# Forward pass of a multi-layer attention network over 2048 tokens

A Trainium2 kernel in Tile, and a series of changes to it. Each change is traced through the code, then its result is given.

The kernel carries 2048 tokens of width 128 through several layers, with the residual held in `xs`. Layer 1 attention runs in 40 units, one for each query block of `QB` and head pair; for each unit `u_max` multiplies queries by key chunks on TensorE and reduces them on VectorE, and `u_maxend` sends the resulting per-query shift by DMA to row 64 of `q2t[u % 2][0]` and row 0 of `q2t[u % 2][1]`. The loop of `l1_attn` takes 16 key tiles per unit: two matmuls accumulate into one PSUM tile, the second of them through `k2t`, whose row of ones adds the shift, and ScalarE then applies `Exp`. The list `MP` and the counter `mdone` set how far the maxima run ahead of that loop. Tile derives the waits for data from the order in which the code reads and writes each tile.

## The inputs

The reference program's inputs, by name, type and shape:

~~~text
L0_attn_x: float32 [1, 2048, 128]
L0_attn_Wqkv: float32 [384, 128]
L0_attn_bqkv: float32 [384]
L0_attn_Wo: float32 [128, 128]
L0_attn_bo: float32 [128]
L0_ffn_w1: float32 [128, 512]
L0_ffn_b1: float32 [512]
L0_ffn_w2: float32 [512, 128]
L0_ffn_b2: float32 [128]
L1_attn_Wq: float32 [128, 16, 64]
L1_attn_bq: float32 [16, 64]
L1_attn_Wk: float32 [128, 16, 64]
L1_attn_bk: float32 [16, 64]
L1_attn_Wv: float32 [128, 16, 64]
L1_attn_bv: float32 [16, 64]
L1_attn_Wo: float32 [16, 64, 128]
L1_attn_bo: float32 [128]
L1_ffn_w_gate: int32 [384, 128]
L1_ffn_w_up: int32 [384, 128]
L1_ffn_w_down: int32 [128, 384]
L2_attn_Wp: float32 [128, 128]
L2_attn_bp: float32 [128]
L2_attn_Wq: float32 [128, 128]
L2_attn_bq: float32 [128]
L2_attn_Wk: float32 [128, 128]
L2_attn_bk: float32 [128]
L2_attn_Wv: float32 [128, 128]
L2_attn_bv: float32 [128]
L2_attn_Wo: float32 [128, 128]
L2_attn_bo: float32 [128]
L2_ffn_router_w: float32 [128, 8]
L2_ffn_router_b: float32 [8]
L2_ffn_expert_w: float32 [8, 128, 128]
L2_ffn_expert_b: float32 [8, 128]
L3_attn_Wk: float32 [32, 128]
L3_attn_Wv: float32 [32, 128]
L3_attn_Wq: float32 [32, 128]
L3_attn_Wo: float32 [128, 32]
L3_attn_ckw: float32 [32, 4]
L3_attn_ckb: float32 [32]
L3_attn_cvw: float32 [32, 4]
L3_attn_cvb: float32 [32]
L3_attn_cqw: float32 [32, 4]
L3_attn_cqb: float32 [32]
L3_attn_mW1: float32 [32, 32]
L3_attn_mW2: float32 [32, 32]
L3_attn_aW: float32 [32, 128]
L3_attn_ab: float32 [32]
L3_attn_eW: float32 [32, 128]
L3_attn_eb: float32 [32]
L3_attn_tW: float32 [32, 128]
L3_attn_tb: float32 [32]
L3_attn_norm_g: float32 [128]
L3_attn_gW: float32 [128, 128]
L3_attn_gb: float32 [128]
L3_ffn_gate_w: float32 [8, 128]
L3_ffn_gate_b: float32 [8]
L3_ffn_w1: float32 [8, 128, 176]
L3_ffn_b1: float32 [8, 176]
L3_ffn_w3: float32 [8, 128, 176]
L3_ffn_b3: float32 [8, 176]
L3_ffn_w2: float32 [8, 176, 128]
L3_ffn_b2: float32 [8, 128]
L3_ffn_sw1: float32 [128, 176]
L3_ffn_sb1: float32 [176]
L3_ffn_sw3: float32 [128, 176]
L3_ffn_sb3: float32 [176]
L3_ffn_sw2: float32 [176, 128]
L3_ffn_sb2: float32 [128]
~~~

## The kernel

This version passes the check below. Parts that the changes do not touch are left out, as marked.

~~~python
import math
from contextlib import ExitStack
import concourse.bass as bass
import concourse.tile as tile
from concourse import mybir
from concourse.masks import make_identity
from concourse._compat import with_exitstack
F32 = mybir.dt.float32
F32R = mybir.dt.float32r
BF16 = mybir.dt.bfloat16
I32 = mybir.dt.int32
AF = mybir.ActivationFunctionType
ALU = mybir.AluOpType
AX = mybir.AxisListType
PSUM = bass.MemoryType.PSUM
DRAM = bass.MemoryType.DRAM
S = 2048
D = 128
NT = S // 128
H0, HD0 = 16, 8
H1, HD1 = 16, 64
NP1 = H1 // 2
# ... lines 23 to 25 left out
CH = 64
NCH = S // CH
ATANH = (1.0000000039388743, 0.3333315796754013, 0.20012426861749952, 0.13980709417165652, 0.14087328632693624)
WCH, WD, WC, WB, WA, WE = 0.7, 0.7, 0.7, 0.7, 0.7, 0.4
def _pack_layout(items):
    off, at = {}, 0
    for name, width in items:
        off[name] = (at, width)
        at += width
    return off, at
PA_ITEMS = [("wq", 128), ("wk", 128), ("bq", 1), ("bk", 1), ("wv", 128), ("wo", 128), ("w1", 512), ("w2", 512),
            ("b1", 4)]
PB_ITEMS = [("wk", 1024), ("wv", 1024)]
PC_ITEMS = [("wq", 1024), ("wo", 1024), ("bq", 8), ("bk", 8), ("bv", 8), ("bo", 1),
# ... lines 40 to 45 left out
PD_ITEMS = [("wo3", 128), ("m1t", 32), ("m2t", 32), ("m2", 32)]
PR_ITEMS = [("bo2", 128), ("rb", 8), ("gb", 8), ("ng", 128), ("gb3", 128)]
PR0_ITEMS = [("bv0", 128), ("bo0", 128), ("b2", 128)]
PA, NA = _pack_layout(PA_ITEMS)
PB, NB = _pack_layout(PB_ITEMS)
PC, NC_ = _pack_layout(PC_ITEMS)
PD, ND = _pack_layout(PD_ITEMS)
PR, NR = _pack_layout(PR_ITEMS)
PR0, NR0 = _pack_layout(PR0_ITEMS)
def run_all(g):
    for _ in g:
        pass
@with_exitstack
def body(ctx: ExitStack, tc: tile.TileContext, x, pa, pb, pc, pi, pd, pr, pr0, pe, pw, out, stop=99):
    nc = tc.nc
    cst = ctx.enter_context(tc.tile_pool(name="cst", bufs=1))
    dram = ctx.enter_context(tc.tile_pool(name="dram", bufs=1, space=DRAM))
    psx = ExitStack()
    PS = {}
    def psum_pools(st, mx, bg, ch):
        psx.close()
        PS["st"] = psx.enter_context(tc.tile_pool(name=f"ps_st{st}", bufs=st, space=PSUM, reuse_waits="tile"))
        PS["mx"] = psx.enter_context(tc.tile_pool(name=f"ps_mx{mx}", bufs=mx, space=PSUM, reuse_waits="tile"))
        if ch:
            PS["ch"] = psx.enter_context(tc.tile_pool(name="ps_ch", bufs=ch, space=PSUM, reuse_waits="tile"))
        if bg:
            PS["bg"] = psx.enter_context(tc.tile_pool(name=f"ps_bg{bg}", bufs=bg, space=PSUM, reuse_waits="tile"))
    psum_pools(3, 5, 0, 0)
    sm = ctx.enter_context(tc.tile_pool(name="sm", bufs=3))
    tp = ctx.enter_context(tc.tile_pool(name="tp", bufs=2))
    pp = ctx.enter_context(tc.tile_pool(name="pp", bufs=7))
    cur = [None]
    ring = {}
    def mi():
        return PS[ring.get(cur[0], "mx")].tile([128, 512], F32, name="mi", tag="mi")
    def amx():
        return PS["mx"].tile([128, 512], F32, name="mi", tag="mi")
    def mm(o, lhsT, rhs, start=True, stop=True, **kw):
        return nc.tensor.matmul(o, lhsT, rhs, start=start, stop=stop, **kw)
    ident = cst.tile([128, 128], F32, name="ident")
    make_identity(nc, ident)
    mhalf = cst.tile([128, 4], F32, name="mhalf")
    nc.vector.memset(mhalf, -0.5)
    xs = cst.tile([128, NT, 128], F32, name="xs")
    xv = x.rearrange("(c p) d -> p c d", p=128)
    prs = cst.tile([128, NR], F32, name="prs")
    mid = ctx.enter_context(tc.tile_pool(name="mid", bufs=1))
    pcs = mid.tile([128, NC_], F32, name="pcs")
    wi = mid.tile([128, 1152], F32, name="wi")
    ones = mid.tile([128, 32], F32, name="ones")
    bq8 = mid.tile([128, 8], F32, name="bq8")
    bo1 = mid.tile([128, 1], F32, name="bo1")
    kmp = ctx.enter_context(tc.tile_pool(name="kmp", bufs=3))
    l1x = ctx.enter_context(tc.tile_pool(name="l1x", bufs=2))
    l1q = ctx.enter_context(tc.tile_pool(name="l1q", bufs=6))
    e0ctx = ExitStack()
    e0 = e0ctx.enter_context(tc.tile_pool(name="e0", bufs=1, side="right"))
    e0w = e0ctx.enter_context(tc.tile_pool(name="e0w", bufs=2, side="right"))
    pas = e0.tile([128, NA], F32, name="pas")
    pr0s = e0.tile([128, NR0], F32, name="pr0s")
    pbs = e0.tile([128, NB], F32, name="pbs")
# ... lines 107 to 111 left out
    def C(n, i=0, w=None):
        o, ww = PC[n]
        return pcs[:, o + i:o + i + (w or ww)]
    def A(n, i=0, w=None):
        o, ww = PA[n]
        return pas[:, o + i:o + i + (w or ww)]
    def R0(n):
        o, w = PR0[n]
        return pr0s[:, o:o + w]
    def R(n):
        o, w = PR[n]
        return prs[:, o:o + w]
    def ln_norm(c0, n):
        mv = sm.tile([128, 4, 2], F32, name="mv", tag="mv")
        for i in range(n):
            st = sm.tile([128, 6], F32, name="bst", tag="bst")
            nc.vector.bn_stats(st, xs[:, c0 + i, :])
            nc.vector.bn_aggr(mv[:, i, :], st)
        ve = sm.tile([128, 4], F32, name="ve", tag="ve")
        nc.vector.tensor_scalar(ve[:, :n], mv[:, :n, 1], 1e-5, None, ALU.add)
        rs = sm.tile([128, 4], F32, name="rs", tag="rs")
        nc.gpsimd.tensor_tensor(rs[:, :n], ve[:, :n], mhalf[:, :n], ALU.pow)
        xn = tp.tile([128, 2, 128], F32, name="xn2", tag="xn2", bufs=4)
        for i in range(n):
            nc.vector.tensor_scalar(xn[:, i, :], xs[:, c0 + i, :], mv[:, i, 0:1], rs[:, i:i + 1],
                                    ALU.subtract, ALU.mult)
        return xn
    def ln_T(c0, n, dst):
        ln_tr(ln_norm(c0, n), n, dst)
    def ln_tr(xn, n, dst):
        t = mi()
        for i in range(n):
            nc.tensor.transpose(t[:, i * 128:(i + 1) * 128], xn[:, i, :], ident)
        nc.scalar.copy(dst, t[:, :n * 128])
    def add_sT(f, c0, n):
        t = mi()
        for i in range(n):
            nc.tensor.transpose(t[:, i * 128:(i + 1) * 128], f[:, i * 128:(i + 1) * 128], ident)
        nc.vector.tensor_tensor(xs[:, c0:c0 + n, :], xs[:, c0:c0 + n, :],
                                t[:, :n * 128].rearrange("p (c d) -> p c d", d=128), ALU.add)
    kad = dram.tile([H1, 128, S], F32, name="kad")
    vd = dram.tile([NP1, 128, NT, 128], F32, name="vd")
    xnd = dram.tile([128, S], F32, name="xnd")
    QB = [(0, 512, 512), (512, 384, 388), (896, 512, 512), (1408, 384, 384), (1792, 256, 256)]
    EXTRA = (1792, 2047)
    units = [(qb, p) for qb in range(len(QB)) for p in range(NP1)]
    qhh, qfs, kmx, mx1 = {}, {}, {}, {}
    slot2 = [0]
    xq = {}
    def u_qprep(u):
        qb, p = units[u]
        t0, tn, n = QB[qb]
        if p == 0:
            xq[qb] = l1x.tile([128, 512], F32, name="xq", tag="xq", bufs=1)
            if n != tn:
                nc.gpsimd.memset(xq[qb][:, tn:], 0.0)
                for i, t in enumerate(EXTRA):
                    nc.sync.dma_start(xq[qb][:, tn + i:tn + i + 1], xnd[:, t:t + 1])
            nc.sync.dma_start(xq[qb][:, :tn], xnd[:, t0:t0 + tn])
        n = 128 * -(-n // 128)
        ps = mi()
        mm(ps[:, :n], C("wq", p * 128, 128), xq[qb][:, :n])
        qf = l1x.tile([128, 512], F32, name="qf", tag="qf")
        nc.scalar.activation(qf[:, :n], ps[:, :n], AF.Identity, bias=bq8[:, p:p + 1], scale=0.125)
        qa = l1q.tile([128, 512], F32R, name="qh", tag="qh")
        qb_ = l1q.tile([128, 512], F32R, name="qh", tag="qh")
        nc.scalar.copy(qa[0:64, :n], qf[0:64, :n])
        nc.scalar.copy(qa[64:128, :n], qf[0:64, :n])
        nc.scalar.copy(qb_[0:64, :n], qf[64:128, :n])
        nc.scalar.copy(qb_[64:128, :n], qf[64:128, :n])
        qhh[u] = (qa, qb_)
        qfs[u] = qf
    def u_qlow(u):
        n = QB[units[u][0]][2]
        qa, qb_ = qhh[u]
        qf = qfs.pop(u)
        nc.vector.tensor_tensor(q2t[u % 2][0][0:64, :n], qf[0:64, :n], qa[0:64, :n].bitcast(F32), ALU.subtract)
        nc.vector.tensor_tensor(q2t[u % 2][1][64:128, :n], qf[64:128, :n], qb_[64:128, :n].bitcast(F32),
                                ALU.subtract)
    def u_loadm(u, c):
        _, p = units[u]
        t = kmp.tile([128, 512], F32R, name="km", tag="km")
        cs = slice(c * 512, (c + 1) * 512)
        nc.sync.dma_start(t[0:64, :].bitcast(F32), kad[2 * p, 0:64, cs])
        nc.sync.dma_start(t[64:128, :].bitcast(F32), kad[2 * p + 1, 64:128, cs])
        kmx[(u, c)] = t
    def u_max(u, i):
        qb, p = units[u]
        nq = -(-QB[qb][2] // 128)
        c, qt = divmod(i, nq)
        if i == 0:
            mx1[u] = sm.tile([128, 2, 4, 4], F32, name="mx1", tag="mx1")
        for e in range(2):
            ps = amx()
            rows = slice(64 * e, 64 * e + 64)
            mm(ps, qhh[u][e][rows, qt * 128:(qt + 1) * 128], kmx[(u, c)][rows, :])
            nc.vector.tensor_reduce(mx1[u][:, e, qt, c:c + 1], ps, AX.X, ALU.max)
    def u_maxend(u):
        qb, p = units[u]
        nq = -(-QB[qb][2] // 128)
        m = sm.tile([128, 2, 4], F32, name="m1", tag="m1")
        nc.vector.tensor_reduce(m[:, :, :nq], mx1.pop(u)[:, :, :nq, :], AX.X, ALU.max)
        t = amx()
        mb = sm.tile([4, 2, 128], F32R, name="mb1", tag="mb1", bufs=2)
# ... lines 216 to 218 left out
        for e, row in ((0, 64), (1, 0)):
            nc.sync.dma_start(
                q2t[u % 2][e][row:row + 1, :nq * 128].bitcast(F32).rearrange("o (j t) -> o j t", t=128),
                mb[:nq, e, :].bitcast(F32))
    def pairs(u):
        return 4 * -(-QB[units[u][0]][2] // 128)
    MP = [(u, i) for u in range(2) for i in range(pairs(u) * 3 // 4)]
    EARLY = len(MP)
    MP += [(u, i) for u in range(2) for i in range(pairs(u) * 3 // 4, pairs(u))]
    MP += [(u, i) for u in range(2, len(units)) for i in range(pairs(u))]
    MC = []
    for u, i in MP:
        c = (u, i * 4 // pairs(u))
        if c not in MC:
            MC.append(c)
    mdone, mcl = [0], [0]
    mleft = {u: pairs(u) for u in range(len(units))}
    def max_upto(n, ahead=8):
        n = min(n, len(MP))
        while mdone[0] < n:
            u, i = MP[mdone[0]]
            u2, i2 = MP[min(mdone[0] + ahead, len(MP) - 1)]
            upto = MC.index((u2, i2 * 4 // pairs(u2)))
            while mcl[0] <= upto:
                if MC[mcl[0]][1] == 3 and not keys_done:
                    break
                u_loadm(*MC[mcl[0]])
                mcl[0] += 1
            if i == 0 and u < 2:
                u_qprep(u)
            u_max(u, i)
            mdone[0] += 1
            mleft[u] -= 1
            if mleft[u] == 0:
                u_maxend(u)
    keys_done = []
    l0ctx = ExitStack()
    l0 = l0ctx.enter_context(tc.tile_pool(name="l0", bufs=1))
    l0w = l0ctx.enter_context(tc.tile_pool(name="l0w", bufs=2))
    qd = dram.tile([16, 6, 8, S], BF16, name="qd")
    kd = dram.tile([16, 6, 8, S], BF16, name="kd")
    PARTS = {"q": ((0, 3, 5), (1, 4), (2,)), "k": ((0, 1, 2), (3, 4), (5,))}
    NKQ = 3
    kop = [l0.tile([128, S], BF16, name=f"kop{i}") for i in range(NKQ)]
    qop = [l0.tile([128, S], BF16, name=f"qop{i}") for i in range(NKQ)]
    vop = [l0.tile([128, 16, 32], F32, name=f"vop{i}") for i in range(NKQ)]
    xnT = l0.tile([128, S], F32, name="xnT")
    def l0_clear(i):
        if i == 0:
            for t in (kop[i], qop[i]):
                nc.scalar.mul(t, mhalf[:, 0:1].to_broadcast([128, S]), 0.0)
        else:
            nc.gpsimd.memset(kop[i].bitcast(F32), 0.0)
            nc.gpsimd.memset(qop[i].bitcast(F32), 0.0)
        nc.gpsimd.memset(kop[i][96:98, :], 1.0)
        nc.gpsimd.memset(vop[i], 0.0)
        nc.gpsimd.memset(vop[i][:, :, 8:9], 1.0)
    def l0_qk(c0, n):
        w = n * 128
        cols = slice(c0 * 128, c0 * 128 + w)
        ln_T(c0, n, xnT[:, cols])
        for wn, bi, dst, parts in (("wq", "bq", qd, PARTS["q"]), ("wk", "bk", kd, PARTS["k"])):
            ps = mi()
            mm(ps[:, :w], A(wn), xnT[:, cols])
            f = e0w.tile([128, 256], F32, name="qkf", tag="qkf")
            nc.scalar.activation(f[:, :w], ps[:, :w], AF.Identity, bias=A(bi))
            pc3 = e0w.tile([128, 3, 256], BF16, name="pc3", tag="pc3")
# ... lines 286 to 293 left out
    def l0_load(h):
        i = h % NKQ
        hc = slice(h * 128, (h + 1) * 128)
        for t, src in ((qop[i], qd), (kop[i], kd)):
            nc.sync.dma_start(t[0:48, :].rearrange("r (j t) -> r j t", t=128),
                              src.rearrange("j c d t -> (c d) j t")[:, :, hc])
        ps = mi()
        mm(ps[:, :128], xnT[:, h * 128:(h + 1) * 128], A("wv"))
        nc.vector.tensor_tensor(vop[i][:, :, 0:8], ps[:, :128].rearrange("p (j d) -> p j d", d=8),
                                R0("bv0").rearrange("p (j d) -> p j d", d=8), ALU.add)
    mxt = {}
    def l0_max_step(h, j, kbs=range(4)):
        i = h % NKQ
        if j == 0 and kbs[0] == 0:
            mxt[h] = l0w.tile([128, 16, 4], F32, name="mx4", tag="mx4")
        for kb in kbs:
            ps = mi()
            mm(ps, qop[i][0:96, j * 128:(j + 1) * 128], kop[i][0:96, kb * 512:(kb + 1) * 512])
            nc.vector.tensor_reduce(mxt[h][:, j, kb:kb + 1], ps, AX.X, ALU.max)
    def l0_max_end(h):
        i = h % NKQ
        m = l0w.tile([128, 16], F32, name="m0", tag="m0")
        nc.vector.tensor_reduce(m, mxt.pop(h), AX.X, ALU.max)
        t = mi()
        nc.tensor.transpose(t[:16, :128], m, ident)
        mb = l0w.tile([16, 2, 128], BF16, name="mb", tag="mb")
        nc.scalar.mul(mb[:, 0, :], t[:16, :128], -1.0)
        nc.vector.scalar_tensor_tensor(mb[:, 1, :], t[:16, :128], -1.0, mb[:, 0, :], ALU.mult, ALU.subtract)
        for c in range(2):
            nc.sync.dma_start(qop[i][96 + c:97 + c, :].rearrange("o (j t) -> o j t", t=128), mb[:, c, :])
    later = []
    def after(n, fn):
        later.append([n, fn])
    def tick():
        due = []
        for it in later:
            it[0] -= 1
            if it[0] <= 0:
                due.append(it)
        for it in due:
            later.remove(it)
            it[1]()
    def l0_end1(h, pv):
        ob = l0w.tile([128, 512], F32, name="ob", tag="ob")
        nc.scalar.copy(ob, pv)
        after(2, lambda: l0_end2(h, ob))
    def l0_end2(h, ob):
        t = mi()
        for jj in range(4):
            nc.tensor.transpose(t[:, jj * 128:(jj + 1) * 128], ob[:, jj * 128:(jj + 1) * 128], ident)
        tv = t.rearrange("p (jj g c) -> p g jj c", g=4, c=32)
        rec = l0w.tile([128, 16], F32, name="rec0", tag="rec0")
        nc.vector.reciprocal(rec.rearrange("p (g j) -> p g j", g=4), tv[:, :, :, 8])
        va = l0w.tile([128, 128], F32, name="va", tag="va")
        nc.vector.tensor_tensor(
            va.rearrange("p (g j d) -> p g j d", g=4, j=4), tv[:, :, :, 0:8],
            rec.rearrange("p (g j) -> p g j", g=4).unsqueeze(3).to_broadcast([128, 4, 4, 8]), ALU.mult)
        after(2, lambda: l0_end3(h, va))
    def l0_end3(h, va):
        t = mi()
        nc.tensor.transpose(t[:, :128], va, ident)
        vT = l0w.tile([128, 128], F32, name="vT", tag="vT")
        nc.scalar.copy(vT, t[:, :128])
        after(1, lambda: l0_end4(h, vT))
    def l0_end4(h, vT):
        t = mi()
        mm(t[:, :128], vT, A("wo"))
        nc.gpsimd.tensor_tensor(xs[:, h, :], xs[:, h, :], R0("bo0"), ALU.add)
        nc.vector.tensor_tensor(xs[:, h, :], xs[:, h, :], t[:, :128], ALU.add)
    def l0_attn():
        LEAD = 19
        N = 16 * H0
        pvt = {}
        prev = None
        def do_max(g, kb):
            if g < N:
                l0_max_step(g // 16, g % 16, (kb,))
                if g % 16 == 15 and kb == 3:
                    l0_max_end(g // 16)
        def do_pv(g, pts):
            h, j = divmod(g, 16)
            i = h % NKQ
            if j == 0:
                pvt[h] = mi()
            for q in range(4):
                mm(pvt[h][32 * q:32 * q + 32, :], vop[i][:, j, :], pts[q], start=(j == 0), stop=(j == 15),
                   tile_position=(0, 32 * q))
            if j == 15:
                l0_end1(h, pvt.pop(h))
        l0_load(0)
        for g in range(LEAD):
            for kb in range(4):
                do_max(g, kb)
# ... lines 387 to 402 left out
        for g in range(N):
            h, j = divmod(g, 16)
            i = h % NKQ
            if j == 2 and h + 2 < H0:
                l0_load(h + 2)
            if g in (4, 12, 20, 28, 36, 44):
                l0_qk(4 + g // 4 // 2 * 2, 2)
            pts = []
            for q in range(4):
                ps = PS["st"].tile([128, 512], F32, name="mi", tag="mi")
                mm(ps, kop[i][:, j * 128:(j + 1) * 128], qop[i][:, q * 512:(q + 1) * 512])
                p = pp.tile([128, 512], F32, name="P", tag="P")
                nc.scalar.activation(p, ps, AF.Exp, scale=1.0 / math.sqrt(HD0))
                pts.append(p)
                do_max(g + LEAD, q)
                if q == 1 and prev is not None:
                    do_pv(*prev)
            prev = (g, pts)
# ... lines 421 to 424 left out
            tick()
    def tok(t, i):
        return t[:, i * 128:(i + 1) * 128]
    def l0_post(c0, n):
        w = n * 128
        cols = slice(c0 * 128, c0 * 128 + w)
        xn = ln_norm(c0, n)
        yield
        xt = e0w.tile([128, 256], F32, name="xt0", tag="xt0")
# ... lines 434 to 438 left out
        for k2 in range(2):
# ... lines 440 to 442 left out
            for i in range(2):
                g = e0w.tile([128, 256], F32, name="g0", tag=f"g0_{2 * k2 + i}")
                nc.scalar.activation(g[:, :w], ps[:, i * w:(i + 1) * w], AF.Gelu, bias=A("b1", 2 * k2 + i, 1))
                gs.append(g)
        yield
        yield
# ... lines 449 to 457 left out
        xn1 = e0w.tile([128, 256], F32, name="xn1", tag="xn1")
# ... lines 459 to 461 left out
        for half in range(2):
            for q in range(2):
                ps = mi()
                p0 = 4 * half + 2 * q
                for i in range(2):
                    mm(ps[:, i * w:(i + 1) * w], pbs[:, (p0 + i) * 128:(p0 + i + 1) * 128], xn1[:, :w])
                kf = e0w.tile([128, 2, 256], F32, name="kf", tag="kf")
                kh = e0w.tile([128, 2, 256], F32R, name="kh", tag="kh")
                kl = e0w.tile([128, 2, 256], F32, name="kl", tag="kl")
                for i in range(2):
                    nc.scalar.activation(kf[:, i, :w], ps[:, i * w:(i + 1) * w], AF.Identity, bias=C("bk", p0 + i, 1))
                nc.scalar.copy(kh[:, :, :w], kf[:, :, :w])
                nc.gpsimd.tensor_tensor(kl[:, :, :w], kf[:, :, :w], kh[:, :, :w].bitcast(F32), ALU.subtract)
                kv = kad.rearrange("(p e) r t -> e r p t", e=2)[:, :, p0:p0 + 2, cols]
                for e in range(2):
                    rows, cross = slice(64 * e, 64 * e + 64), slice(64 - 64 * e, 128 - 64 * e)
                    nc.sync.dma_start(kv[e, rows], kh[rows, :, :w].bitcast(F32))
                    nc.sync.dma_start(kv[e, cross], kl[rows, :, :w])
                yield
        for i in range(n):
            vt = e0w.tile([128, 1024], F32, name="vt", tag="vt")
            for hf in range(2):
# ... lines 484 to 489 left out
    l0_clear(0)
    posts = []
    for g in l0_attn():
        h, j = divmod(g, 16)
        if g == 60:
            for i in range(3):
                w32 = e0w.tile([128, 384], I32, name="w32", tag="w32")
# ... lines 497 to 499 left out
            nc.gpsimd.memset(ones, 1.0)
        if j == 9 and (h in (2, 4, 6, 8, 10, 12, 14) or h == 15):
            posts.append(l0_post(14, 1) if h == 15 else l0_post(h - 2, 2))
        if posts and next(posts[0], 0) == 0:
            posts.pop(0)
        if g >= 16 * H0 - 18:
            max_upto(g - 16 * H0 + 19)
    posts.append(l0_post(15, 1))
    for p in posts:
        for _ in p:
            max_upto(min(mdone[0] + 1, EARLY))
    keys_done.append(1)
    l0ctx.close()
    smd = dram.tile([48, 2, 512], F32, name="smd")
    rcd = dram.tile([48, 2, 512], F32, name="rcd")
    ps = mi()
    for p in range(8):
        mm(ps[:, :1], C("wo", p * 128, 128), C("bv", p, 1), start=(p == 0), stop=(p == 7))
    nc.vector.tensor_tensor(bo1, ps[:, :1], C("bo"), ALU.add)
    e0ctx.close()
    psum_pools(2, 3, 3, 0)
    l1 = ctx.enter_context(tc.tile_pool(name="l1", bufs=1, reuse_waits="tile"))
    kap = ctx.enter_context(tc.tile_pool(name="kap", bufs=3, reuse_waits="tile"))
    l1w = ctx.enter_context(tc.tile_pool(name="l1w", bufs=2, reuse_waits="tile"))
    l1a = ctx.enter_context(tc.tile_pool(name="l1a", bufs=3, reuse_waits="tile"))
    NK2 = 3
    KC = 256
    k2t = [[l1.tile([128, KC], F32R, name=f"k2_{i}{e}") for e in "ab"] for i in range(NK2)]
    q2t = [[l1.tile([128, 512], F32R, name=f"q2_{i}{e}") for e in "ab"] for i in range(2)]
    for i in range(NK2):
        nc.gpsimd.memset(k2t[i][0].bitcast(F32), 0.0)
        nc.gpsimd.memset(k2t[i][1].bitcast(F32), 0.0)
        nc.gpsimd.memset(k2t[i][0][64:65, :].bitcast(F32), 1.0)
        nc.gpsimd.memset(k2t[i][1][0:1, :].bitcast(F32), 1.0)
    for i in range(2):
        nc.gpsimd.memset(q2t[i][0].bitcast(F32), 0.0)
        nc.gpsimd.memset(q2t[i][1].bitcast(F32), 0.0)
    opool = ctx.enter_context(tc.tile_pool(name="opool", bufs=4, reuse_waits="tile"))
    def u_loadk(u, c):
        _, p = units[u]
        s2 = slot2[0]
        slot2[0] = (s2 + 1) % NK2
        cs = slice(c * KC, (c + 1) * KC)
        t = kap.tile([128, 2, KC], F32R, name="ka", tag="ka")
        nc.sync.dma_start(t.bitcast(F32), kad[2 * p:2 * p + 2, :, cs].rearrange("h p t -> p h t"))
        nc.sync.dma_start(k2t[s2][0][0:64, :].bitcast(F32), kad[2 * p, 0:64, cs])
        nc.sync.dma_start(k2t[s2][1][64:128, :].bitcast(F32), kad[2 * p + 1, 64:128, cs])
        v = kap.tile([128, KC // 128, 128], F32, name="vc", tag="vc")
        nc.sync.dma_start(v, vd[p, :, KC // 128 * c:KC // 128 * (c + 1), :])
        return t, k2t[s2], v
    O = {}
    def u_end(u, pv, accs):
        qb, p = units[u]
        n = QB[qb][2]
        o = opool.tile([128, 512], F32, name="o", tag="o")
# ... lines 555 to 558 left out
        sr = l1w.tile([64, 512], F32, name="sr", tag="sr", bufs=1)
# ... lines 560 to 564 left out
        sc = sm.tile([128, 2, 4], F32, name="sc", tag="sc")
        nc.sync.dma_start(sc[:np_, :, :w], smd[u, :, :n].rearrange("e (q w) -> q e w", w=w))
        rc = sm.tile([128, 2, 4], F32, name="rc", tag="rc")
        nc.vector.reciprocal(rc[:np_, :, :w], sc[:np_, :, :w])
        nc.sync.dma_start(rcd[u, :, :n].rearrange("e (q w) -> q e w", w=w), rc[:np_, :, :w])
        rb = l1w.tile([128, 512], F32, name="rb", tag="rb", bufs=1)
# ... lines 571 to 577 left out
    def stage_wo(qb, half):
        t0, tn, n = QB[qb]
        ps = mi()
        for p in range(4 * half, 4 * half + 4):
            mm(ps[:, :n], C("wo", p * 128, 128), O.pop(p)[:, :n], start=(p % 4 == 0), stop=(p % 4 == 3))
        if half == 0:
            w = l1w.tile([128, 512], F32, name="wac", tag="wac", bufs=1)
            nc.scalar.activation(w[:, :n], ps[:, :n], AF.Identity, bias=bo1)
            wacc[qb] = w
            return
# ... lines 588 to 590 left out
        if n != tn:
            ne = len(EXTRA)
            xm = edge_x[0] = sm.tile([ne, 128], F32, name="xm", tag="xm", bufs=1)
            for i, t in enumerate(EXTRA):
# ... lines 595 to 599 left out
    DVE_T = (5, 10, 15)
    def l1_attn():
        LEAD = 3
        U = len(units)
        prev = None
        st8 = {}
        NCK = 16 * 128 // KC
        SPC = KC // 128
        before = [0]
        for u in range(U):
            before.append(before[-1] + pairs(u))
        def max_at(g):
            if g < 16 * U:
                max_upto(before[g // 16] + pairs(g // 16) * (g % 16 + 1) // 16)
            else:
                max_upto(len(MP))
        def do_pv(g, pts, v):
            u, k = divmod(g, 16)
            qb, p = units[u]
            n = QB[qb][2]
            if k == 0:
                st8[u] = amx()
            for e in range(2):
                mm(st8[u][64 * e:64 * e + 64, :n], v[:, k % (KC // 128), 64 * e:64 * e + 64], pts[e][:, :n],
                   start=(k == 0), stop=(k == 15))
            if k == 15:
                u_end(u, st8.pop(u), acc.pop(u))
        acc = {}
        first = {}
        def do_sum(u, k, e, pt, n):
# ... lines 630 to 635 left out
            if len(f[nm]) == 1:
                t = l1a.tile([128, 512], F32, name="ac" + nm, tag="ac" + nm)
# ... lines 638 to 644 left out
                nc.vector.tensor_tensor(td[:, :n], td[:, :n], f["g"][0][:, :n], ALU.add)
                a[e] = td
                del first[(u, e)]
        max_upto(EARLY + pairs(0) // 4)
        u_qlow(0)
        max_upto(EARLY + pairs(0) // 2)
        nxt = [u_loadk(0, 0), u_loadk(0, 1)]
        for g in range(16 * U):
            u, k = divmod(g, 16)
            qb, p = units[u]
            n = QB[qb][2]
            if k == 6 and u + 2 < U:
                u_qprep(u + 2)
            if k == 3 and u + 1 < U:
                u_qlow(u + 1)
            if k % SPC == 0:
                ka, k2, v = nxt.pop(0)
                g2 = g + 2 * SPC
                if g2 < 16 * U:
                    nxt.append(u_loadk(g2 // 16, (g2 % 16) // SPC))
            pts = []
            ks = slice((k % SPC) * 128, (k % SPC) * 128 + 128)
            for e in range(2):
                ps = PS["st"].tile([128, 512], F32, name="mi", tag="mi")
                mm(ps[:, :n], ka[:, e, ks], qhh[u][e][:, :n], stop=False)
                mm(ps[:, :n], k2[e][:, ks], q2t[u % 2][e][:, :n], start=False)
                pt = pp.tile([128, 512], F32, name="P", tag="P")
                nc.scalar.activation(pt[:, :n], ps[:, :n], AF.Exp)
                pts.append(pt)
            max_at(g + 16 + LEAD)
            for e in range(2):
                do_sum(u, k, e, pts[e], n)
# ... lines 677 to 681 left out
    BN = 256
    BT = BN // 128
    BN3, BT3, BC3 = 128, 1, 2
    bgp = ctx.enter_context(tc.tile_pool(name="bgp", bufs=2))
    bg1 = ctx.enter_context(tc.tile_pool(name="bg1", bufs=1))
    bgw = ctx.enter_context(tc.tile_pool(name="bgw", bufs=3))
    NB_ = S // BN
    edge = bg1.tile([128, NB_, 2, 2], F32, name="edge")
    kvq2 = {}
    rsc = 1.0 / math.sqrt(8.0)
    w2m = bg1.tile([128, 384], F32, name="w2m")
    b2m = bg1.tile([128, 3], F32, name="b2m")
# ... lines 694 to 701 left out
    pes = bg1.tile([9, 256], F32, name="pes")
    nc.sync.dma_start(pes, pe)
    pds = bg1.tile([32, ND], F32, name="pds")
    nc.sync.dma_start(pds, pd)
    bd8 = bg1.tile([128, 16, 8], F32, name="bd8")
# ... lines 707 to 711 left out
    wrev = bg1.tile([128, BT, 8], F32, name="wrev")
    for i in range(8):
        nc.gpsimd.memset(wrev[:, :, i:i + 1], float(8 - i))
    def bt(tag, bufs=None):
        return bgp.tile([128, BN], F32, name=tag, tag=tag) if bufs is None else \
            bgp.tile([128, BN], F32, name=tag, tag=tag, bufs=bufs)
    def add_tok(ps, c0):
        nc.vector.tensor_tensor(xs[:, c0:c0 + BT, :], xs[:, c0:c0 + BT, :],
                                ps[:, :BN].rearrange("p (c d) -> p c d", d=128), ALU.add)
    def stage_a(b):
# ... lines 722 to 728 left out
        for k in range(3):
# ... lines 730 to 736 left out
            nc.vector.scalar_tensor_tensor(h, th, 0.5, ps[:, BN:], ALU.mult, ALU.mult)
            hs.append(h)
            yield
        yield
# ... lines 741 to 751 left out
        kv = kvq2[b] = bgp.tile([128, 3, BN + 2], F32, name="kv2", tag="kv2", bufs=3)
# ... lines 753 to 764 left out
    def stage_m():
        xm, ne = edge_x[0], len(EXTRA)
        def norm_T():
            st = sm.tile([ne, 6], F32, name="mst", tag="mst", bufs=1)
            mv = sm.tile([ne, 3], F32, name="mmv", tag="mmv", bufs=1)
# ... lines 770 to 806 left out
    def stage_b(b):
# ... lines 808 to 814 left out
        for i in range(3):
            pr_ = bt("hb", 3)
            nc.gpsimd.tensor_tensor(pr_, kv[:, 2, 1:1 + BN], kv[:, 0, i:i + BN], ALU.mult)
            prs_.append(pr_)
        yield
        yield
        sc = bgp.tile([128, 3, BN], F32, name="sc3", tag="sc3", bufs=1)
# ... lines 822 to 860 left out
        gt = bgw.tile([128, 4, BT, 8], F32, name="gt", tag="gt")
# ... lines 862 to 864 left out
        r1 = bgw.tile([128, 4, BT], F32, name="r1", tag="r1")
# ... lines 866 to 883 left out
        oT = bgw.tile([8, BN], F32, name="oT", tag="oT", bufs=2)
# ... lines 885 to 900 left out
    l3p = ctx.enter_context(tc.tile_pool(name="l3p", bufs=2))
    l3c = ctx.enter_context(tc.tile_pool(name="l3c", bufs=2))
    i1 = bg1.tile([64, 2, 32], F32, name="i1")
    i2 = bg1.tile([64, 2, 32], F32, name="i2")
# ... lines 905 to 910 left out
    cmean = bg1.tile([96, 2, 64], F32, name="cmean")
# ... lines 912 to 914 left out
    haeb = bg1.tile([96, 1], F32, name="haeb")
    nc.vector.tensor_scalar(haeb, C("aeb")[0:96], 0.5, None, ALU.mult)
    hist = bg1.tile([128, 3], F32, name="hist")
    nc.vector.memset(hist, 0.0)
    nonst = bg1.tile([64, BC3, CH], F32, name="nonst")
    nc.vector.memset(nonst, 1.0)
    nc.vector.memset(nonst[:, :, 0:1], 0.0)
    st0 = bg1.tile([64, 96], F32, name="st0")
    w2d0 = bg1.tile([32, 32], F32, name="w2d0")
# ... lines 924 to 929 left out
    def lt(shape, tag, bufs=1, pool=None):
        return (pool or l3p).tile(shape, F32, name=tag, tag=tag, bufs=bufs)
    P3 = {}
    def stage_c(b):
# ... lines 934 to 964 left out
        nc.scalar.activation(sx[64:96, :], ps[64:96, :BN3], AF.Identity, bias=C("aeb")[64:96])
        nc.vector.scalar_tensor_tensor(ae[64:96, :], sx[64:96, :], -1.0, sx[64:96, :], ALU.mult, ALU.min)
        u, w, y, q = (sp[64:96, i, :] for i in range(4))
        nc.scalar.activation(u, ae[64:96, :], AF.Exp)
# ... lines 969 to 1008 left out
        nc.vector.tensor_copy(om[32:64, :], e_[32:64, :])
        ab = d["ab"] = lt([64, BN3], "ab", 2)
        nc.vector.tensor_tensor_scan(ab, omn, om, 0.0, ALU.mult, ALU.add)
        qab = d["qab"] = lt([64, BN3], "qab", 2)
        nc.gpsimd.tensor_tensor(qab, qd_, ab, ALU.mult)
        yield
        last = lambda t: t.rearrange("p (c t) -> p c t", t=CH)[:, :, CH - 1:CH]
        g1 = d["g"] = lt([64, BC3, 64], "g1", 2)
        gt_ = lt([64, BC3, 64], "sE")
        fl = lambda t: t.rearrange("p a b -> p (a b)")
        for t, i_, l_ in ((g1, i1, ab), (gt_, i2, e_)):
            nc.gpsimd.tensor_tensor(t, fl(i_).unsqueeze(1).to_broadcast([64, BC3, 64]),
                                    last(l_).to_broadcast([64, BC3, 64]), ALU.mult)
# ... lines 1022 to 1045 left out
        for c in range(BC3):
            cs = slice(c * CH, (c + 1) * CH)
            mm(ps[0:64, cs], kf[:, cs], qd_[0:32, cs])
        m1 = d["m1"] = lt([64, BN3], "m1_", 2)
        nc.vector.tensor_tensor(m1, ps[0:64, :BN3], cc, ALU.mult)
# ... lines 1051 to 1055 left out
    def chunk(b, c):
        d = P3[b]
        cs = slice(c * CH, (c + 1) * CH)
        X, w2 = state["x"], state["w2"]
        d["xs"].append(X)
        kf, v2f, kvt = d["kf"][:, cs], d["v2f"][:, cs], d["kvt"]
        ps = mi()
        zf, zt = ps[0:32, 0:64], ps[0:64, 64:96]
# ... lines 1064 to 1069 left out
        nc.scalar.activation(tht, zt, AF.Tanh, scale=0.5)
        af = d["af"][:, cs]
        at = lt([64, 32], "at", 2, l3c)
        nc.vector.scalar_tensor_tensor(af, thf, 1.0, zf, ALU.add, ALU.mult)
# ... lines 1074 to 1102 left out
        ff = lt([64, 2], "ff", 2, l3c)
        nc.vector.tensor_scalar(ff[:, 0:1], rr[:, 3:4], 1.0, -0.025, ALU.min, ALU.mult)
        nc.vector.tensor_scalar(ff[:, 1:2], rr[:, 3:4], 1.0, -0.1, ALU.min, ALU.mult)
        yield
        dzn, en = d["dz"][:, c], d["en"][:, c, :]
# ... lines 1108 to 1124 left out
    def stage_d(b):
# ... lines 1126 to 1128 left out
        for c in range(BC3):
            cs = slice(c * CH, (c + 1) * CH)
            mm(ps[0:64, cs], d["xs"][c][:, 0:64], d["qab"][:, cs], stop=False)
            mm(ps[0:64, cs], d["dz"][:, c].rearrange("p a b -> p (a b)"), d["m1"][:, cs], start=False)
        th = lt([64, BN3], "hth")
        nc.scalar.activation(th, ps[0:64, :BN3], AF.Tanh, scale=0.5)
        h2 = lt([64, BN3], "h2")
        nc.vector.scalar_tensor_tensor(h2, th, 1.0, ps[0:64, :BN3], ALU.add, ALU.mult)
        nc.vector.scalar_tensor_tensor(th, h2, 0.5, d["ab"], ALU.mult, ALU.mult)
        yield
        ps = mi()
        for c in range(BC3):
            cs = slice(c * CH, (c + 1) * CH)
            mm(ps[0:64, cs], d["af"][:, cs], h2[0:32, cs])
        m2 = lt([64, BN3], "m2_")
        nc.vector.scalar_tensor_tensor(m2, ps[0:64, :BN3], 0.25, d["c"], ALU.mult, ALU.mult)
        yield
        ps = mi()
        for c in range(BC3):
            cs = slice(c * CH, (c + 1) * CH)
            mm(ps[0:32, cs], d["xs"][c][:, 64:96], th[:, cs], stop=False)
            mm(ps[0:32, cs], d["en"][:, c, :], m2[:, cs], start=False)
        rt = lt([32, BN3], "rt")
        nc.scalar.copy(rt, ps[0:32, :BN3])
        yield
        for i in range(BT3):
            ts_ = slice(i * 128, (i + 1) * 128)
            ps = mi()
            mm(ps[:, 0:128], rt[:, ts_], pds[:, PD["wo3"][0]:PD["wo3"][0] + 128])
# ... lines 1158 to 1168 left out
    rwd = dram.tile([9, S], F32, name="rwd")
    EW = 4
    def stage_e(b):
# ... lines 1172 to 1180 left out
        gt = bgw.tile([128, 4, BT, 8], F32, name="gt", tag="gt")
        lg, bs, eq, oh = (gt[:, k] for k in range(4))
        r1 = bgw.tile([128, 4, BT], F32, name="r1", tag="r1")
# ... lines 1184 to 1192 left out
        rw = bgw.tile([128, BT, 9], F32, name="rw_", tag="rw_")
# ... lines 1194 to 1211 left out
        rT = bgw.tile([9, 2, BN], F32, name="rT", tag="rT", bufs=1)
# ... lines 1213 to 1216 left out
        def load(k):
            nr = min(128, NH3 - 128 * k)
            w = bgw.tile([128, 3, 128], F32, name="w3s", tag="w3s", bufs=EW)
            nc.sync.dma_start(w, pw[k].rearrange("p (a m) -> p a m", a=3))
            rb_ = bt("rwb", EW)
            r0 = 128 * k
            while r0 < 128 * k + nr:
                e = r0 // FH3
                r1_ = min(128 * k + nr, (e + 1) * FH3)
                nc.sync.dma_start(rb_[r0 - 128 * k:r1_ - 128 * k, :],
                                  rwd[e:e + 1, t0:t0 + BN].to_broadcast([r1_ - r0, BN]))
# ... lines 1228 to 1249 left out
        def part2(k):
            nr, w, th = ld.pop(k)
            for i in range(BT):
                mm(tok(ac, i), tok(th[:nr], i), w[:nr, 2, :], start=False, stop=(k == NHT3 - 1 and i == BT - 1))
        for k in range(NHT3 + 2):
            if k + 2 < NHT3:
# ... lines 1256 to 1266 left out
    reached = [-1]
    def wait(*keys):
        while not all(k in emitted for k in keys):
            yield False
    def mark(key, g):
        for _ in g:
            yield True
        emitted.add(key)
    QOF = [next(i for i, (t0, tn, _) in enumerate(QB) if t0 + tn >= BN * (b + 1)) for b in range(NB_)]
    def s_a():
        for b in range(NB_):
            yield from wait(("q", QOF[b]))
            if b == 2:
                yield from mark("m", stage_m())
            if b >= 2:
                yield from wait(("b", b - 2))
            yield from mark(("a", b), stage_a(b))
    def s_b():
        for b in range(NB_):
            yield from wait("m", ("a", 0), ("a", b), ("a", b + 1) if b < NB_ - 2 else ("a", b))
            yield from mark(("b", b), stage_b(b))
    def s_c():
        for b3 in range(2 * NB_):
            yield from wait(("b", b3 // 2))
            if b3 >= 2:
                yield from wait(("d", b3 - 2))
            yield from mark(("c", b3), stage_c(b3))
    def s_ch():
        for b3 in range(2 * NB_):
            yield from wait(("c", b3))
            for c in range(BC3):
                yield from mark(("h", b3, c), chunk(b3, c))
            emitted.add(("h", b3))
    def s_d():
        for b3 in range(2 * NB_):
            yield from wait(("h", b3))
            yield from mark(("d", b3), stage_d(b3))
    def s_e():
        for b in range(NB_):
            yield from wait(("d", 2 * b), ("d", 2 * b + 1))
            yield from mark(("e", b), stage_e(b))
    ends = []
    at = 0
    for qb in range(len(QB)):
        at += 16 * NP1
        ends.append(at + 10)
    streams = [[s_ch(), WCH, 0.0, "ch"], [s_d(), WD, 0.0, "d"], [s_c(), WC, 0.0, "c"], [s_b(), WB, 0.0, "b"],
               [s_a(), WA, 0.0, "a"], [s_e(), WE, 0.0, "e"]]
    def bg_step():
        live = False
        for st in streams:
# ... lines 1318 to 1322 left out
            while st[2] >= 1.0:
                st[2] -= 1.0
                r = next(st[0], None)
                if r is None:
                    st[0] = None
# ... lines 1328 to 1336 left out
    for g in l1_attn():
        for qb in range(len(QB)):
            if g >= ends[qb]:
                emitted.add(("q", qb))
        bg_step()
    for qb in range(len(QB)):
        emitted.add(("q", qb))
    ring.update(a="bg", b="bg", c="st", d="st", e="mx")
    while bg_step():
        pass
def _lay(inputs):
    import numpy as np
    f = {k: np.asarray(v) for k, v in inputs.items()}
    def c(a):
        return np.ascontiguousarray(a)
    def colsof(v, n):
        o = np.zeros((128 * n,), v.dtype)
        o[:v.size] = v.reshape(-1)
        return o.reshape(n, 128).T
    def ktiles(w, n):
        o = np.zeros((128 * n, w.shape[1]), w.dtype)
        o[:w.shape[0]] = w
        return o.reshape(n, 128, w.shape[1]).transpose(1, 0, 2).reshape(128, -1)
    def rows(v, n=128):
        o = np.zeros((n,) + v.shape[1:], v.dtype)
        o[:v.shape[0]] = v
        return o
    W = f["L0_attn_Wqkv"].reshape(16, 3, 8, 128)
    bb = f["L0_attn_bqkv"].reshape(16, 3, 8)
    wA = {"wq": W[:, 0].reshape(128, 128).T, "wk": W[:, 1].reshape(128, 128).T, "wv": W[:, 2].reshape(128, 128).T,
          "wo": f["L0_attn_Wo"].T, "w1": f["L0_ffn_w1"], "w2": ktiles(f["L0_ffn_w2"], 4),
          "bq": bb[:, 0].reshape(128, 1), "bk": bb[:, 1].reshape(128, 1),
          "b1": colsof(f["L0_ffn_b1"], 4)}
    wB = {"wk": f["L1_attn_Wk"].reshape(128, 1024), "wv": f["L1_attn_Wv"].reshape(128, 1024)}
    def cat13(a, s):
        o = np.concatenate([a.transpose(1, 0, 2).reshape(a.shape[1], -1), s], axis=1)
        z = np.zeros((o.shape[0], 1664), o.dtype)
        z[:, :o.shape[1]] = o
        return z
    kvq_w = np.concatenate([f["L3_attn_Wq"], f["L3_attn_Wq"], f["L3_attn_Wk"], f["L3_attn_Wv"]], 0).T
    aet_w = np.concatenate([f["L3_attn_aW"], f["L3_attn_eW"], f["L3_attn_tW"]], 0).T
    wC = {"wq": f["L1_attn_Wq"].reshape(128, 1024), "wo": ktiles(f["L1_attn_Wo"].reshape(1024, 128), 8),
          "bq": colsof(f["L1_attn_bq"], 8), "bk": colsof(f["L1_attn_bk"], 8), "bv": colsof(f["L1_attn_bv"], 8), "bo": colsof(f["L1_attn_bo"], 1),
          "p2n": f["L2_attn_Wp"], "q2": f["L2_attn_Wq"].T, "k2": f["L2_attn_Wk"].T, "v2": f["L2_attn_Wv"].T,
# ... lines 1381 to 1398 left out
    def pack(items, d):
        for n, w in items:
            assert d[n].shape[1] == w, (n, d[n].shape, w)
        return c(np.concatenate([d[n] for n, _ in items], axis=1))
# ... lines 1403 to 1408 left out
_NAMES = ["x", "pa", "pb", "pc", "pi", "pd", "pr", "pr0", "pe", "pw"]
def kernel(**inputs):
# ... lines 1411 to 1415 left out
    for n in _NAMES:
        arrays[f"in_{n}_dram"] = a[n]
        args.append(nc.dram_tensor(f"in_{n}_dram", a[n].shape, mybir.dt.from_np(a[n].dtype),
                                   kind="ExternalInput").ap())
    args.append(nc.dram_tensor("out_0_dram", (S, D), F32, kind="ExternalOutput").ap())
# ... lines 1421 to 1425 left out
~~~

## The check

Each version is built for the chip and then run in the instruction-level simulator with its race detector on. The run must end, and the outputs must be finite and agree with the reference within bounds. A version can fail by a data race (a PSUM bank conflict among them), a semaphore race, a deadlock, NaN or inf, wrong values, a read of memory that it has not written, or a refusal by the build. The simulator fills memory that was never written with NaN and refuses most reads of bytes that still belong to an earlier tile. Tile gives a tile its slot at its first write; tiles of one tag take their slots in the order in which the code first writes them, while other ready work may be reordered; a deadlock over slots is found when the kernel is built.

## Change 1, to the kernel above

This one passes the check and is taken as given; a later change starts from it.

~~~diff
--- before.py
+++ after.py
@@ -98,6 +98,7 @@
     kmp = ctx.enter_context(tc.tile_pool(name="kmp", bufs=3))
     l1x = ctx.enter_context(tc.tile_pool(name="l1x", bufs=2))
     l1q = ctx.enter_context(tc.tile_pool(name="l1q", bufs=6))
+    q2t = [[mid.tile([128, 512], F32R, name=f"q2_{i}{e}") for e in "ab"] for i in range(2)]
     e0ctx = ExitStack()
     e0 = e0ctx.enter_context(tc.tile_pool(name="e0", bufs=1, side="right"))
     e0w = e0ctx.enter_context(tc.tile_pool(name="e0w", bufs=2, side="right"))
@@ -188,12 +189,12 @@
         nc.vector.tensor_tensor(q2t[u % 2][0][0:64, :n], qf[0:64, :n], qa[0:64, :n].bitcast(F32), ALU.subtract)
         nc.vector.tensor_tensor(q2t[u % 2][1][64:128, :n], qf[64:128, :n], qb_[64:128, :n].bitcast(F32),
                                 ALU.subtract)
-    def u_loadm(u, c):
+    def u_loadm(u, c, n=512):
         _, p = units[u]
         t = kmp.tile([128, 512], F32R, name="km", tag="km")
-        cs = slice(c * 512, (c + 1) * 512)
-        nc.sync.dma_start(t[0:64, :].bitcast(F32), kad[2 * p, 0:64, cs])
-        nc.sync.dma_start(t[64:128, :].bitcast(F32), kad[2 * p + 1, 64:128, cs])
+        cs = slice(c * 512, c * 512 + n)
+        nc.sync.dma_start(t[0:64, :n].bitcast(F32), kad[2 * p, 0:64, cs])
+        nc.sync.dma_start(t[64:128, :n].bitcast(F32), kad[2 * p + 1, 64:128, cs])
         kmx[(u, c)] = t
     def u_max(u, i):
         qb, p = units[u]
@@ -222,10 +223,8 @@
                 mb[:nq, e, :].bitcast(F32))
     def pairs(u):
         return 4 * -(-QB[units[u][0]][2] // 128)
-    MP = [(u, i) for u in range(2) for i in range(pairs(u) * 3 // 4)]
-    EARLY = len(MP)
-    MP += [(u, i) for u in range(2) for i in range(pairs(u) * 3 // 4, pairs(u))]
-    MP += [(u, i) for u in range(2, len(units)) for i in range(pairs(u))]
+    MP = [(u, i) for u in range(len(units)) for i in range(pairs(u))]
+    EARLY = pairs(0) * 3 // 4
     MC = []
     for u, i in MP:
         c = (u, i * 4 // pairs(u))
@@ -244,7 +243,7 @@
                     break
                 u_loadm(*MC[mcl[0]])
                 mcl[0] += 1
-            if i == 0 and u < 2:
+            if i == 0 and u == 0:
                 u_qprep(u)
             u_max(u, i)
             mdone[0] += 1
@@ -425,7 +424,7 @@
             tick()
     def tok(t, i):
         return t[:, i * 128:(i + 1) * 128]
-    def l0_post(c0, n):
+    def l0_post(c0, n, keys=None):
         w = n * 128
         cols = slice(c0 * 128, c0 * 128 + w)
         xn = ln_norm(c0, n)
@@ -477,6 +476,8 @@
                     rows, cross = slice(64 * e, 64 * e + 64), slice(64 - 64 * e, 128 - 64 * e)
                     nc.sync.dma_start(kv[e, rows], kh[rows, :, :w].bitcast(F32))
                     nc.sync.dma_start(kv[e, cross], kl[rows, :, :w])
+                if keys and p0 == 0:
+                    keys(kh)
                 yield
         for i in range(n):
             vt = e0w.tile([128, 1024], F32, name="vt", tag="vt")
@@ -500,22 +501,36 @@
             nc.gpsimd.memset(ones, 1.0)
         if j == 9 and (h in (2, 4, 6, 8, 10, 12, 14) or h == 15):
             posts.append(l0_post(14, 1) if h == 15 else l0_post(h - 2, 2))
+        if g == 66:
+            for i in range(2):
+                nc.gpsimd.memset(q2t[i][0].bitcast(F32), 0.0)
+                nc.gpsimd.memset(q2t[i][1].bitcast(F32), 0.0)
+        if g == 70:
+            ps = mi()
+            for p in range(8):
+                mm(ps[:, :1], C("wo", p * 128, 128), C("bv", p, 1), start=(p == 0), stop=(p == 7))
+            nc.vector.tensor_tensor(bo1, ps[:, :1], C("bo"), ALU.add)
         if posts and next(posts[0], 0) == 0:
             posts.pop(0)
         if g >= 16 * H0 - 18:
-            max_upto(g - 16 * H0 + 19)
-    posts.append(l0_post(15, 1))
-    for p in posts:
-        for _ in p:
-            max_upto(min(mdone[0] + 1, EARLY))
+            max_upto(min(g - 16 * H0 + 19, EARLY))
+        if g == 16 * H0 - 6:
+            u_qprep(1)
+    def first_keys(kh):
+        for p in posts:
+            run_all(p)
+        max_upto(EARLY)
+        u_loadm(0, 3, 384)
+        nc.vector.tensor_copy(kmx[(0, 3)][:, 384:], kh[:, 0, 0:128].bitcast(F32))
+        mcl[0] = 4
+        max_upto(pairs(0))
+    for _ in l0_post(15, 1, first_keys):
+        for p in posts:
+            next(p, None)
     keys_done.append(1)
     l0ctx.close()
     smd = dram.tile([48, 2, 512], F32, name="smd")
     rcd = dram.tile([48, 2, 512], F32, name="rcd")
-    ps = mi()
-    for p in range(8):
-        mm(ps[:, :1], C("wo", p * 128, 128), C("bv", p, 1), start=(p == 0), stop=(p == 7))
-    nc.vector.tensor_tensor(bo1, ps[:, :1], C("bo"), ALU.add)
     e0ctx.close()
     psum_pools(2, 3, 3, 0)
     l1 = ctx.enter_context(tc.tile_pool(name="l1", bufs=1, reuse_waits="tile"))
@@ -525,7 +540,6 @@
     NK2 = 3
     KC = 256
     k2t = [[l1.tile([128, KC], F32R, name=f"k2_{i}{e}") for e in "ab"] for i in range(NK2)]
-    q2t = [[l1.tile([128, 512], F32R, name=f"q2_{i}{e}") for e in "ab"] for i in range(2)]
     for i in range(NK2):
         nc.gpsimd.memset(k2t[i][0].bitcast(F32), 0.0)
         nc.gpsimd.memset(k2t[i][1].bitcast(F32), 0.0)
~~~

## Change 2, to the kernel above

~~~diff
--- before.py
+++ after.py
@@ -645,9 +645,8 @@
                 nc.vector.tensor_tensor(td[:, :n], td[:, :n], f["g"][0][:, :n], ALU.add)
                 a[e] = td
                 del first[(u, e)]
-        max_upto(EARLY + pairs(0) // 4)
+        max_at(16 + LEAD - 1)
         u_qlow(0)
-        max_upto(EARLY + pairs(0) // 2)
         nxt = [u_loadk(0, 0), u_loadk(0, 1)]
         for g in range(16 * U):
             u, k = divmod(g, 16)
~~~

The change replaces the two `max_upto` calls around `u_qlow(0)` with one call, `max_at(16 + LEAD - 1)`, placed before it. Two things are to be checked: whether `u_maxend(0)` is issued before unit 0's first key matmul reads `q2t[0]`, given the order of `MP`, and whether `u_maxend(1)` is issued before unit 1's first key matmul reads `q2t[1]`.

`MP` lists (0, 0) to (0, 11), then (1, 0) to (1, 11), which makes `EARLY` 24; (0, 12) to (0, 15) follow at indices 24 to 27. `mleft[0]` starts at 16, so `u_maxend(0)` needs `max_upto(28)`. The calls before `l1_attn` go no further than 24, and `max_at(16 + LEAD - 1)` asks for 16 + 16 * 3 // 16 = 19. In the loop, trip `g` issues its matmuls and then calls `max_at(g + 16 + LEAD)`, which asks for g + 20 and reaches 28 at g = 8. The key matmuls of g = 0 to 8 therefore read row 64 of `q2t[0][0]` and row 0 of `q2t[0][1]` while both hold the memset's 0.0.

Unit 1 is complete at 32, asked for at g = 12. Its first key matmul comes at g = 16, so it reads its shift.

For unit 0, key tiles 0 to 8 enter `Exp` unshifted and tiles 9 to 15 shifted, yet `st8[0]` accumulates all 16. A softmax row tolerates only one shift, so heads 0 and 1 get wrong values for queries 0 to 511.

Verdict: it gives wrong values.

Result: the version gave wrong values.

~~~text
output 0 (1, 2048, 128): relative error 9.483e-02 (under 2e-2 is asked for); farthest at (0, 263, 78): -7895.49072265625 for 2.651721954345703
~~~

## Change 3, on top of change 1

~~~diff
--- before.py
+++ after.py
@@ -531,6 +531,10 @@
     l0ctx.close()
     smd = dram.tile([48, 2, 512], F32, name="smd")
     rcd = dram.tile([48, 2, 512], F32, name="rcd")
+    ps = mi()
+    for p in range(8):
+        mm(ps[:, :1], C("wo", p * 128, 128), C("bv", p, 1), start=(p == 0), stop=(p == 7))
+    nc.vector.tensor_tensor(bo1, ps[:, :1], C("bo"), ALU.add)
     e0ctx.close()
     psum_pools(2, 3, 3, 0)
     l1 = ctx.enter_context(tc.tile_pool(name="l1", bufs=1, reuse_waits="tile"))
@@ -545,9 +549,6 @@
         nc.gpsimd.memset(k2t[i][1].bitcast(F32), 0.0)
         nc.gpsimd.memset(k2t[i][0][64:65, :].bitcast(F32), 1.0)
         nc.gpsimd.memset(k2t[i][1][0:1, :].bitcast(F32), 1.0)
-    for i in range(2):
-        nc.gpsimd.memset(q2t[i][0].bitcast(F32), 0.0)
-        nc.gpsimd.memset(q2t[i][1].bitcast(F32), 0.0)
     opool = ctx.enter_context(tc.tile_pool(name="opool", bufs=4, reuse_waits="tile"))
     def u_loadk(u, c):
         _, p = units[u]
@@ -659,9 +660,7 @@
                 nc.vector.tensor_tensor(td[:, :n], td[:, :n], f["g"][0][:, :n], ALU.add)
                 a[e] = td
                 del first[(u, e)]
-        max_upto(EARLY + pairs(0) // 4)
         u_qlow(0)
-        max_upto(EARLY + pairs(0) // 2)
         nxt = [u_loadk(0, 0), u_loadk(0, 1)]
         for g in range(16 * U):
             u, k = divmod(g, 16)
~~~

The change computes `bo1` again after the first layer, drops the `q2t` memsets that follow those of `k2t`, and drops both `max_upto` calls around `u_qlow(0)`. Two things are to be checked: whether the memsets at `g == 66` leave every row of `q2t` written before the key loop reads it, and whether `u_maxend(0)` is issued before unit 0's first key matmul.

The memsets at `g == 66` cover all 128 rows and 512 columns of the four tiles. These live in `mid`, which is entered on `ctx`, stays open and gives each name its own bytes. Later writers are `u_qlow`, on rows 0 to 63 of `q2t[u % 2][0]` and rows 64 to 127 of `q2t[u % 2][1]`, and the DMAs of `u_maxend`, on row 64 and row 0. The other rows keep 0.0, so every row is written. The dropped memsets stood after `first_keys` and cleared the shift rows; nothing after `first_keys` clears them now.

`first_keys` calls `max_upto(EARLY)`, which is 12, and then `max_upto(pairs(0))`, which is 16. `MP` runs unit by unit, so `mleft[0]` reaches 0 there and `u_maxend(0)` is issued before `l0ctx.close()`, ahead of `l1_attn`. The first dropped call asks for 16 and makes no trip. The second asks for 20, which `max_at(g + 16 + LEAD)` requests at g = 0; unit 1 reaches 32 at g = 12, before its first key matmul at g = 16.

`bo1` receives the same eight-matmul sum twice, before `stage_wo` reads it.

Verdict: it passes the check.

Result: the version passed the check.

## Change 4, on top of change 3

~~~diff
--- before.py
+++ after.py
@@ -476,8 +476,6 @@
                     rows, cross = slice(64 * e, 64 * e + 64), slice(64 - 64 * e, 128 - 64 * e)
                     nc.sync.dma_start(kv[e, rows], kh[rows, :, :w].bitcast(F32))
                     nc.sync.dma_start(kv[e, cross], kl[rows, :, :w])
-                if keys and p0 == 0:
-                    keys(kh)
                 yield
         for i in range(n):
             vt = e0w.tile([128, 1024], F32, name="vt", tag="vt")
@@ -531,10 +529,6 @@
     l0ctx.close()
     smd = dram.tile([48, 2, 512], F32, name="smd")
     rcd = dram.tile([48, 2, 512], F32, name="rcd")
-    ps = mi()
-    for p in range(8):
-        mm(ps[:, :1], C("wo", p * 128, 128), C("bv", p, 1), start=(p == 0), stop=(p == 7))
-    nc.vector.tensor_tensor(bo1, ps[:, :1], C("bo"), ALU.add)
     e0ctx.close()
     psum_pools(2, 3, 3, 0)
     l1 = ctx.enter_context(tc.tile_pool(name="l1", bufs=1, reuse_waits="tile"))
~~~

The change removes the `keys(kh)` call from `l0_post`, so `first_keys` is no longer run, and removes the later of the two `bo1` computations. Two things are to be checked: whether every generator in `posts` still runs to its end before `l0ctx.close()`, and whether `u_maxend(0)` is issued before unit 0's first key matmul reads `q2t[0]`.

In the lines printed, `run_all(p)` stands only in `first_keys`, which nothing calls now. The generators in `posts` are stepped by the main loop, one step of `posts[0]` per trip, and by the loop over `l0_post(15, 1, first_keys)`, one step each per yield. What decides lies at the second place, whatever the yields in lines left out add up to.

The main loop caps its calls at `EARLY`, so `mdone[0]` stands at 12 from g = 249. `first_keys` held the only call beyond 12 ahead of `l1_attn`. At g = 0 the key matmuls read `q2t[0]`, whose row 64 in `q2t[0][0]` and row 0 in `q2t[0][1]` still hold 0.0 from the memsets at `g == 66`. Only after them does `max_at(19)` ask for 16 + 4 = 20, which runs (0, 12) to (0, 15) and issues `u_maxend(0)`.

Key tile 0 of unit 0 thus enters `Exp` unshifted, tiles 1 to 15 shifted, and `st8[0]` adds all 16. Heads 0 and 1 come out wrong for queries 0 to 511. The removed `bo1` lines are harmless, since `bo1` is written at `g == 70`.

Verdict: it gives wrong values.

Result: the version gave wrong values.

~~~text
output 0 (1, 2048, 128): relative error 1.759e-01 (under 2e-2 is asked for); farthest at (0, 263, 78): -8193.3486328125 for 2.6517601013183594
~~~

## Change 5, to the kernel above

~~~diff
--- before.py
+++ after.py
@@ -531,9 +531,6 @@
         nc.gpsimd.memset(k2t[i][1].bitcast(F32), 0.0)
         nc.gpsimd.memset(k2t[i][0][64:65, :].bitcast(F32), 1.0)
         nc.gpsimd.memset(k2t[i][1][0:1, :].bitcast(F32), 1.0)
-    for i in range(2):
-        nc.gpsimd.memset(q2t[i][0].bitcast(F32), 0.0)
-        nc.gpsimd.memset(q2t[i][1].bitcast(F32), 0.0)
     opool = ctx.enter_context(tc.tile_pool(name="opool", bufs=4, reuse_waits="tile"))
     def u_loadk(u, c):
         _, p = units[u]
@@ -645,9 +642,7 @@
                 nc.vector.tensor_tensor(td[:, :n], td[:, :n], f["g"][0][:, :n], ALU.add)
                 a[e] = td
                 del first[(u, e)]
-        max_upto(EARLY + pairs(0) // 4)
         u_qlow(0)
-        max_upto(EARLY + pairs(0) // 2)
         nxt = [u_loadk(0, 0), u_loadk(0, 1)]
         for g in range(16 * U):
             u, k = divmod(g, 16)
~~~

The change removes the memsets that zero the four `q2t` tiles and the two `max_upto` calls around `u_qlow(0)`. Two things are to be checked: whether every row of `q2t` that the 128-row key matmul reads has been written by then, and whether `u_maxend(0)` is issued before unit 0's first key matmul.

`q2t` is allocated in `l1`, which is opened after `l0ctx.close()` and takes space that the tiles of `l0` had. Without the memsets, its writers are `u_qlow` and the DMAs of `u_maxend`. `u_qlow(0)` writes rows 0 to 63 of `q2t[0][0]` and rows 64 to 127 of `q2t[0][1]`. At g = 0 the matmul on `q2t[u % 2][e][:, :n]` contracts all 128 rows, first with e = 0. Row 64 of `q2t[0][0]` is unwritten then, and rows 65 to 127 have no writer anywhere in the kernel. Those bytes still belong to an earlier tile, and the simulator refuses the read. On a chip the values would be wrong too, since until the shift arrives the row of ones in `k2t` would add row 64's stale value to the scores.

`MP` puts (0, 12) to (0, 15) at indices 24 to 27, so `u_maxend(0)` needs `max_upto(28)`. `max_at(g + 16 + LEAD)` asks for g + 20, hence 28 at g = 8, after nine trips have issued their key matmuls. That is a second fault, a shift that arrives in the middle of a softmax, but the unwritten rows are met first, at g = 0.

Verdict: it reads memory that it has not written, or goes out of bounds.

Result: the version read memory that it had not written, or went out of bounds.

~~~text
RuntimeError: Attempt to read data for sbuf tensor q2_0a_10756 (id: 1558) accessed memory that's potentially conflicting with
  - kop1_127 (line 262, id: 19)
~~~
